# A change to a kernel

A Trainium2 kernel in raw Bass. Each change is traced through the code before it is run; then its result is given, and at the end why.

## The inputs

From the reference program:

~~~python
kernel_name = 'mk_seq_preln_d1_jaxref_r8_bb622b'
_drawn_inputs = setup_inputs
def setup_inputs(seed: int=0):
    np.random.seed(seed)
    _w = jnp.asarray
    def _L0_attn_setup():
        import jax, jax.numpy as jnp
        import numpy as np
        B, S, D, H = (4, 256, 128, 16)
        HD = D // H
        LN_EPS = 1e-05
        KERN_EPS = 1e-06
        def kernel_func(q, k):
            scores = jnp.einsum('bhqd,bhkd->bhqk', q, k) / jnp.sqrt(jnp.asarray(HD, q.dtype))
            w = jax.nn.relu(scores)
            return w / (jnp.sum(w, axis=-1, keepdims=True) + KERN_EPS)
        key = jax.random.key(seed)
        k1, k2, k3 = jax.random.split(key, 3)
        scale = 1.0 / np.sqrt(D)
        return {'x': jax.random.normal(k1, (B, S, D), dtype=jnp.float32), 'w_qkv': jax.random.normal(k2, (D, 3 * D), dtype=jnp.float32) * scale, 'w_out': jax.random.normal(k3, (D, D), dtype=jnp.float32) * scale, 'b_out': jnp.zeros((D,), dtype=jnp.float32), 'gamma': jnp.ones((D,), dtype=jnp.float32), 'beta': jnp.zeros((D,), dtype=jnp.float32)}
    _L0_attn_in = _L0_attn_setup()
    def _L0_ffn_setup():
        import jax, jax.numpy as jnp
        import numpy as np
        INPUT_SIZE = 128
        OUTPUT_SIZE = 128
        key = jax.random.key(seed)
        kx, kt, kp, ktn, kpn = jax.random.split(key, 5)
        x = jax.random.normal(kx, (8, 256, INPUT_SIZE), dtype=jnp.float32)
        theta = jax.random.normal(kt, (INPUT_SIZE, OUTPUT_SIZE), dtype=jnp.float32) * 0.02
        phi = jax.random.normal(kp, (INPUT_SIZE, OUTPUT_SIZE), dtype=jnp.float32) * 0.02
        theta_noise = jax.random.normal(ktn, (INPUT_SIZE, OUTPUT_SIZE), dtype=jnp.float32) * 0.01
        phi_noise = jax.random.normal(kpn, (INPUT_SIZE, OUTPUT_SIZE), dtype=jnp.float32) * 0.01
        return {'x': x, 'theta': theta, 'phi': phi, 'theta_noise': theta_noise, 'phi_noise': phi_noise}
    _L0_ffn_in = _L0_ffn_setup()
    _d = {'L0_attn_x': _L0_attn_in['x'], 'L0_attn_w_qkv': _L0_attn_in['w_qkv'], 'L0_attn_w_out': _L0_attn_in['w_out'], 'L0_attn_b_out': _L0_attn_in['b_out'], 'L0_attn_gamma': _L0_attn_in['gamma'], 'L0_attn_beta': _L0_attn_in['beta'], 'L0_ffn_theta': _L0_ffn_in['theta'], 'L0_ffn_phi': _L0_ffn_in['phi'], 'L0_ffn_theta_noise': _L0_ffn_in['theta_noise'], 'L0_ffn_phi_noise': _L0_ffn_in['phi_noise']}
    _x0 = _d['L0_attn_x']
    _d['L0_attn_x'] = jax.random.normal(jax.random.fold_in(jax.random.key(seed), 1), (1, 2048, 128), dtype=_x0.dtype)
    del _x0
    return _d
def setup_inputs(seed=0):
    import zlib
    import numpy as np
    out = dict(_drawn_inputs(seed))
    spreads = {'L0_attn_b_out': (0.0, 0.1), 'L0_attn_gamma': (1.0, 0.2), 'L0_attn_beta': (0.0, 0.1)}
    factors = {'L0_ffn_theta': 8.0, 'L0_ffn_theta_noise': 8.0}
    for name, (base, spread) in spreads.items():
        noise = np.random.default_rng([zlib.crc32(name.encode()), seed]).standard_normal(out[name].shape)
        drawn = base * np.exp(spread * noise) if base else spread * noise
        out[name] = jnp.asarray(drawn.astype(out[name].dtype))
    for name, factor in factors.items():
        out[name] = (out[name] * factor).astype(out[name].dtype)
    return out
~~~

## The kernel

This version passes the check below. Parts that the changes do not touch are left out, as marked.

~~~python
import math
from contextlib import ExitStack
import concourse.bass as bass
from concourse import mybir
F32 = mybir.dt.float32
F32R = mybir.dt.float32r
ALU = mybir.AluOpType
ACT = mybir.ActivationFunctionType
P = 128
S, D, H = 2048, 128, 16
HD = D // H
NT = S // P
TPC = 4
NC = NT // TPC
CW = TPC * P
G = 4
HPG = H // G
VW = 32
STEPS = G * NT
W_STEPS = 4
WARM_UP = 12
TAIL_WARM_UP = 20
PSUM_PAIRS = 3
LN_EPS = 1e-5
DEN_EPS = 1e-6 * math.sqrt(HD)
TWO_PI = 2 * math.pi
ROUND = 1.5 * 2.0**23
TWO_PI_PARTS = (6.28125, 0.0019340515136718750, TWO_PI - 6.28125 - 0.0019340515136718750)
PI_BELOW = 3.1415925
NORM_SEQ = 2
POST_SEQ = 7
class Own:
    def __init__(self, engine, sem, base=0):
        self.engine, self.sem, self.base, self.n = engine, sem, base, 0
    def later(self, instruction):
        self.n += 1
        instruction.then_inc(self.sem, 1)
    def wait(self):
        self.engine.wait_ge(self.sem, self.base + self.n)
    def __call__(self, instruction):
        self.later(instruction)
        self.wait()
def block_kernel(nc, x, w_qkv, w_out, b_out, gamma, beta, theta, phi, theta_noise, phi_noise, out):
    x_v = x.rearrange("o (p t) d -> p (o t) d", p=P)
    out_v = out.rearrange("o (p t) d -> p (o t) d", p=P)
    ctx = ExitStack()
    with ctx:
        def sb(name, shape, dt=F32):
            return ctx.enter_context(nc.sbuf_tensor(name, shape, dt))
        def sem(name):
            return ctx.enter_context(nc.semaphore(name))
        ident = sb("ident", [P, P])
        x_sb = sb("x_sb", [P, NT, D])
        xn = sb("xn", [P, NT, D])
        x_beta = sb("x_beta", [P, NT, D])
        xT = sb("xT", [P, NT * P])
        wqkv_sb = sb("wqkv_sb", [P, 3 * D])
        w3 = sb("w3", [P, 3, D])
# ... lines 59 to 66 left out
        k_rep = sb("k_rep", [P, G, S], F32R)
        q_rep = sb("q_rep", [P, G, CW], F32R)
        v_sb = sb("v_sb", [P, NT, H, VW])
        w_buf = sb("w_buf", [P, W_STEPS, HPG, CW])
        pv_sb = sb("pv_sb", [P, CW])
        den = sb("den", [P, TPC, HPG])
        o_sb = sb("o_sb", [P, TPC, D])
        oT = sb("oT", [P, CW])
        y = sb("y", [P, TPC, D])
        x1 = sb("x1", [P, TPC, D])
        x1T = sb("x1T", [P, CW])
        sq = sb("sq", [P, TPC, 2, D])
        mag = sb("mag", [P, TPC, D])
# ... lines 80 to 94 left out
        sc = [ctx.enter_context(nc.psum_tensor(f"sc{i}", [P, 2, CW], F32)) for i in range(PSUM_PAIRS)]
        pv = [ctx.enter_context(nc.psum_tensor(f"pv{i}", [P, CW], F32)) for i in range(2)]
# ... lines 97 to 134 left out
        ffn_w_ready = sem("ffn_w_ready")
        scores = [sem("scores_act"), sem("scores_dve")]
        relu = [sem("relu_act"), sem("relu_dve")]
        pv_done = sem("pv_done")
        pv_out = sem("pv_out")
# ... lines 140 to 159 left out
        def chunk(c):
            return bass.ds(c * TPC, TPC)
        class Part:
            def __init__(self, j, half=None):
                self.j, self.half = j, half
                self.n = j if half is None else j + half
                self.lo, self.tiles = (0, TPC) if half is None else (2 * half, 2)
                self.own = (post_own[half or 0], POST_SEQ * (0 if half else j))
                if half is None:
                    self.o_bank = self.y_bank = pv[1]
                    self.x1_bank = pv[0]
                else:
                    self.pv_bank, self.o_bank = sc[half][:, 0, :], sc[half][:, 1, :]
                    self.y_bank = sc[2][:, half, :]
                    self.x1_bank = self.pv_bank
            def sl(self):
                return slice(self.lo, self.lo + self.tiles)
            def cols(self):
                return slice(self.lo * P, (self.lo + self.tiles) * P)
            def all(self):
                return range(self.lo, self.lo + self.tiles)
            def rows(self):
                return bass.ds(self.j * TPC + self.lo, self.tiles)
            def pieces(self):
                if self.half is None:
                    return [(2 * self.j + i, range(2 * i, 2 * i + 2), pv[0]) for i in range(2)]
                return [(2 * (self.j + self.half) + i, range(self.lo + i, self.lo + i + 1), bank)
                        for i, bank in enumerate((self.o_bank, self.y_bank))]
        def row(v, d):
            return v[:, :].unsqueeze(1).to_broadcast([P, d, D])
        with nc.Block() as block:
            @block.sync
            def _(sp):
                def replicate_q(c, g):
                    for j in range(4):
                        src = q_lo if j % 2 else q_hi
                        sp.dma_start(
                            q_rep[j:P:4, g, :].bitcast(F32),
                            src[32 * g:32 * g + 32, bass.ds(c * CW, CW)].bitcast(F32),
                        ).then_inc(q_loaded[g], 16)
                def replicate_k(g, lo, n, done, parts=range(4)):
                    for j in parts:
                        src = k_lo if j // 2 else k_hi
                        sp.dma_start(
                            k_rep[j:P:4, g, lo:lo + n].bitcast(F32),
                            src[32 * g:32 * g + 32, lo:lo + n].bitcast(F32),
                        ).then_inc(done, 16)
                def store(part):
                    sp.wait_ge(x2_ready, part.n + 1 if part.half is None else part.j + 2 * part.half + 2)
                    sp.dma_start(out_v[:, part.rows(), :], x2[:, part.sl(), :]).then_inc(stored, 16)
                def next_queries(c, g):
                    if isinstance(c, int):
                        sp.wait_ge(q_lo_ready, c + 2)
                    for s in scores:
                        sp.wait_ge(s, STEPS * c + NT * (g + 1))
                    replicate_q(c + 1, g)
                sp.dma_start(x_sb[:, 0:TPC, :], x_v[:, 0:TPC, :]).then_inc(x_loaded[0], 16)
# ... lines 217 to 224 left out
                for c in range(NC):
                    sp.wait_ge(k_hi_ready, c + 1)
                    replicate_k(0, c * CW, CW, k0_loaded[c], (0, 1))
                    sp.wait_ge(k_lo_ready, c + 1)
                    replicate_k(0, c * CW, CW, k0_loaded[c], (2, 3))
                    if c == 0:
                        sp.wait_ge(q_lo_ready, 1)
                        for j in (1, 3):
                            sp.dma_start(q_rep[j:P:4, 0, :].bitcast(F32),
                                         q_lo[0:32, 0:CW].bitcast(F32)).then_inc(q_loaded[0], 16)
                for g in range(1, G):
                    replicate_q(0, g)
# ... lines 237 to 250 left out
            def _(pool):
# ... lines 252 to 259 left out
                def pad_v(g):
                    heads = slice(HPG * g, HPG * (g + 1))
                    nc.gpsimd.memset(v_sb[:, :, heads, HD + 1:VW], 0.0).then_inc(v_pad, 1)
                    nc.gpsimd.memset(v_sb[:, :, heads, HD:HD + 1], 1.0).then_inc(v_pad, 1)
                def means(c):
                    return mv[:, chunk(c), 0:1].to_broadcast([P, TPC, D])
                def normalise_x(c):
                    pool.wait_ge(rstd_ready, c + 1)
                    nc.gpsimd.tensor_tensor(xn[:, chunk(c), :], x_sb[:, chunk(c), :],
                                            means(c), ALU.subtract).then_inc(centred, 1)
                    pool.wait_ge(centred, c)
                    nc.gpsimd.tensor_tensor(xn[:, chunk(c), :], xn[:, chunk(c), :],
                                            rstd[:, chunk(c)].unsqueeze(2).to_broadcast([P, TPC, D]),
                                            ALU.mult).then_inc(xn_ready, 1)
# ... lines 274 to 276 left out
                for j in (0, 2):
                    pool.dma_start(q_rep[j:P:4, 0, :].bitcast(F32), q_hi[0:32, 0:CW].bitcast(F32)).then_inc(q_first, 16)
                normalise_x(2)
                normalise_x(3)
# ... lines 281 to 295 left out
                def mean_again(part):
                    pool.wait_ge(x1_ready, part.n + 1)
                    nc.gpsimd.tensor_tensor(x2[:, part.sl(), :], x1[:, part.sl(), :],
                                            mv[:, part.rows(), 0:1].to_broadcast([P, part.tiles, D]),
                                            ALU.add).then_inc(mean_back, 1)
                def finish(part):
                    mean_again(part)
                    for n, tiles, _ in part.pieces():
                        sl = slice(tiles.start, tiles.stop)
                        pool.wait_ge(sq_ready, n + 1)
                        nc.gpsimd.tensor_tensor(mag[:, sl, :], sq[:, sl, 0, :], sq[:, sl, 1, :],
                                                ALU.add).then_inc(sum_ready, 1)
                    pool.wait_ge(mag_ready, 2 * part.n + 2)
                    pool.wait_ge(mean_back, part.n + 1)
                    nc.gpsimd.tensor_tensor(x2[:, :, :], x2[:, :, :], mag[:, :, :], ALU.add).then_inc(x2_ready, 1)
# ... lines 311 to 320 left out
            def _(act):
                def root(c):
                    act.wait_ge(var_ready, c + 1)
                    nc.scalar.activation(rstd[:, chunk(c)], inv_var[:, chunk(c)], ACT.Sqrt).then_inc(rstd_ready, 1)
                def take_xT(c):
                    act.wait_ge(xT_done, c + 1)
                    nc.scalar.copy(xT[:, c * CW:(c + 1) * CW], xT_bank[c]).then_inc(xT_ready, 1)
                def take_k(c):
                    act.wait_ge(k_done, c + 1)
                    nc.scalar.copy(k_hi[:, c * CW:(c + 1) * CW], k_bank[c]).then_inc(k_hi_ready, 1)
                def take_q(c):
                    act.wait_ge(q_done, c + 1)
                    nc.scalar.copy(q_hi[:, c * CW:(c + 1) * CW], q_bank[c]).then_inc(q_hi_ready, 1)
                def take_v(c):
                    act.wait_ge(v_done, c + 1)
                    nc.scalar.copy(v_sb[:, chunk(c), :, 0:HD],
                                   v_bank[c].rearrange("p (t h d) -> p t h d", t=TPC, h=H)).then_inc(v_ready, 1)
                root(0)
                take_xT(0)
                root(1)
                take_k(0)
                take_q(0)
                root(2)
                take_xT(1)
                take_v(0)
                take_k(1)
                root(3)
                def relu_step(c, s):
                    act.wait_ge(scores[0], STEPS * c + s + 1)
                    nc.scalar.activation(w_buf[:, s % W_STEPS, 0:2, :], sc[2 * s % PSUM_PAIRS][:, :, :],
                                         ACT.Relu).then_inc(relu[0], 1)
                def take_pv(m, bank):
                    act.wait_ge(pv_done, m + 1)
                    if not isinstance(m, int) or m > 0:
                        act.wait_ge(pvT_done, m)
                    nc.scalar.copy(pv_sb[:, :], bank[:, :]).then_inc(pv_out, 1)
                def trig():
                    act.wait_ge(angles_ready, 1)
                    nc.scalar.activation(ffn_w[:, :, :], angles[:, 0:2, :], ACT.Sin).then_inc(trig_done, 1)
                def sqrt_table():
                    nc.scalar.activation(spare_act[:, :], rstd[:, 0:1], ACT.Sqrt)
                def take_oT(part):
                    act.wait_ge(oT_done, part.n + 1)
                    nc.scalar.copy(oT[:, part.cols()], part.o_bank[:, 0:part.tiles * P]).then_inc(oT_ready, 1)
                def post_root(part):
                    act.wait_ge(iv_ready[0], part.n + 1)
                    nc.scalar.activation(rs_p[:, part.sl()], iv_p[:, 0, part.sl()], ACT.Sqrt).then_inc(rs_ready, 1)
                def take_x1T(part):
                    act.wait_ge(x1T_done, part.n + 1)
                    nc.scalar.copy(x1T[:, part.cols()], part.x1_bank[:, 0:part.tiles * P]).then_inc(x1T_ready, 1)
                def square(part, i):
                    n, tiles, bank = part.pieces()[i]
                    act.wait_ge(ffn_done, n + 1)
                    nc.scalar.activation(sq[:, tiles.start:tiles.stop, :, :].rearrange("p t c d -> p (t c d)"),
                                         bank[:, 0:len(tiles) * 2 * D], ACT.Square).then_inc(sq_ready, 1)
                def magnitude(part, i):
                    n, tiles, _ = part.pieces()[i]
                    if i == 0:
                        act.wait_ge(iv_ready[1], part.n + 1)
                    act.wait_ge(sum_ready, n + 1)
                    for t in tiles:
                        last = nc.scalar.activation(mag[:, t, :], mag[:, t, :], ACT.Sqrt, scale=iv_p[:, 1, t:t + 1])
                    last.then_inc(mag_ready, 1)
                def after_pass(j):
                    part = Part(j)
                    return [((0, 6), lambda: take_oT(part)), ((0, 12), lambda: post_root(part)),
                            ((1, 5), lambda: take_x1T(part)),
                            ((1, 7), lambda: square(part, 0)), ((1, 9), lambda: square(part, 1)),
                            ((1, 11), lambda: magnitude(part, 0)), ((1, 13), lambda: magnitude(part, 1))]
                def run_pass(c, hooks):
                    for g in range(G):
                        for k in range(NT):
                            relu_step(c, NT * g + k)
                            if k == 1 and not (isinstance(c, int) and c == 0 and g == 0):
                                take_pv(G * c + g - 1, pv[(g + 1) % 2])
                            for at, hook in hooks:
                                if at == (g, k):
                                    hook()
                run_pass(0, [((0, 0), lambda: take_v(1)), ((0, 0), lambda: take_xT(2)), ((0, 2), lambda: take_xT(3)),
# ... lines 400 to 402 left out
                             ((3, 8), lambda: take_q(3)), ((2, 12), trig), ((3, 3), sqrt_table)])
                with act.Fori(1, NC) as c:
                    run_pass(c, after_pass(c - 1))
                halves = [Part(NC - 1, 0), Part(NC - 1, 1)]
                act.wait_ge(pv_done, G * NC)
                act.wait_ge(pvT_done, G * NC - 1)
                for part in halves:
                    nc.scalar.copy(pv_sb[:, part.cols()], pv[1][:, part.cols()]).then_inc(pv_out, 1)
# ... lines 411 to 413 left out
                for stage in (square, magnitude):
                    for part in halves:
                        stage(part, 0)
                        stage(part, 1)
            @block.vector
            def _(dve):
                own = Own(dve, ln_own)
                def statistics(c):
                    dve.wait_ge(x_loaded[c], 16)
                    for t in range(c * TPC, (c + 1) * TPC):
                        last = nc.vector.bn_stats(stats[:, t, :], x_sb[:, t, :])
                    own(last)
                    for t in range(c * TPC, (c + 1) * TPC):
                        last = nc.vector.bn_aggr(mv[:, t, :], stats[:, t, :])
                    own(last)
                    own(nc.vector.tensor_scalar_add(inv_var[:, chunk(c)], mv[:, chunk(c), 1], LN_EPS))
                    nc.vector.reciprocal(inv_var[:, chunk(c)], inv_var[:, chunk(c)]).then_inc(var_ready, 1)
                def normalise_x(c):
                    dve.wait_ge(rstd_ready, c + 1)
                    for t in range(c * TPC, (c + 1) * TPC):
                        last = nc.vector.tensor_scalar(xn[:, t, :], x_sb[:, t, :], mv[:, t, 0:1], rstd[:, t:t + 1],
                                                       ALU.subtract, ALU.mult)
                    last.then_inc(xn_ready, 1)
                def low_part(lo, hi, hi_ready, lo_ready, c, bank):
                    cols = slice(c * CW, (c + 1) * CW)
                    dve.wait_ge(hi_ready, c + 1)
                    nc.vector.tensor_tensor(lo[:, cols], bank, hi[:, cols].bitcast(F32),
                                            ALU.subtract).then_inc(lo_ready, 1)
                def take_k(c):
                    low_part(k_lo, k_hi, k_hi_ready, k_lo_ready, c, k_bank[c])
                def take_q(c):
                    low_part(q_lo, q_hi, q_hi_ready, q_lo_ready, c, q_bank[c])
                statistics(0)
                normalise_x(0)
                statistics(1)
                statistics(2)
                take_k(0)
                take_q(0)
                statistics(3)
                take_k(1)
                def relu_step(c, s):
                    dve.wait_ge(scores[1], STEPS * c + s + 1)
                    nc.vector.tensor_scalar(w_buf[:, s % W_STEPS, 2:4, :], sc[(2 * s + 1) % PSUM_PAIRS][:, :, :],
                                            0.0, None, ALU.max).then_inc(relu[1], 1)
                def normalise(m, bank, g, tiles=slice(0, TPC), c=None):
                    own = Own(dve, norm_own, NORM_SEQ * m)
                    n = tiles.stop - tiles.start
                    pvT = bank[:, 0:n * P].rearrange("p (t i v) -> p t i v", t=n, i=HPG)
                    dve.wait_ge(pvT_done, m + 1)
                    own(nc.vector.tensor_scalar_add(den[:, tiles, :], pvT[:, :, :, HD], DEN_EPS))
                    own(nc.vector.reciprocal(den[:, tiles, :], den[:, tiles, :]))
                    if g == 0 and not isinstance(c, int):
                        dve.wait_ge(oT_done, c)
                    nc.vector.tensor_tensor(
                        o_sb[:, tiles, 32 * g:32 * g + 32].rearrange("p t (i d) -> p t i d", i=HPG),
                        pvT[:, :, :, 0:HD], den[:, tiles, :].unsqueeze(3).to_broadcast([P, n, HPG, HD]),
                        ALU.mult).then_inc(normed, 1)
                def trig_angles(own):
                    both = angles[:, 0:2, :]
                    def add_noise():
                        dve.wait_ge(angles_loaded, 64)
                        own(nc.vector.tensor_tensor(both, both, angles[:, 2:4, :], ALU.add))
                    def in_turns():
                        nc.vector.tensor_scalar(turns[:, 0, :], angles[:, 0, :], 1 / TWO_PI, 0.25, ALU.mult, ALU.add)
                        own(nc.vector.tensor_scalar(turns[:, 1, :], angles[:, 1, :], 1 / TWO_PI, None, ALU.mult))
                    def whole_turns():
                        own(nc.vector.tensor_scalar_add(turns[:, :, :], turns[:, :, :], ROUND))
                        own(nc.vector.tensor_scalar_add(turns[:, :, :], turns[:, :, :], -ROUND))
                    def subtract(part):
                        own(nc.vector.scalar_tensor_tensor(out=both, in0=turns[:, :, :], scalar=-part, in1=both,
                                                           op0=ALU.mult, op1=ALU.add))
                    def clamp():
                        own(nc.vector.tensor_scalar_add(angles[:, 0, :], angles[:, 0, :], math.pi / 2))
                        nc.vector.tensor_scalar(both, both, PI_BELOW, -PI_BELOW, ALU.min,
                                                ALU.max).then_inc(angles_ready, 1)
                    return [add_noise, in_turns, whole_turns,
                            *(lambda part=part: subtract(part) for part in TWO_PI_PARTS), clamp]
                def residual(part):
                    dve.wait_ge(proj_done, part.n + 1)
                    nc.vector.tensor_tensor(
                        y[:, part.sl(), :],
                        part.y_bank[:, 0:part.tiles * P].rearrange("p (t d) -> p t d", t=part.tiles),
                        xn[:, part.rows(), :], ALU.add).then_inc(y_ready, 1)
                    dve.wait_ge(y_ready, part.n + 1)
                def post_stats(part, src):
                    for t in part.all():
                        last = nc.vector.bn_stats(stats_p[:, t, :], src[:, t, :])
                    part.chain(last)
                def post_inverse(part, norm):
                    nc.vector.memset(spare[:, :], 0.0)
                    for t in part.all():
                        last = nc.vector.bn_aggr(mv_p[:, t, :], stats_p[:, t, :])
                    part.chain(last)
                    part.chain(nc.vector.tensor_scalar_add(iv_p[:, norm, part.sl()], mv_p[:, part.sl(), 1], LN_EPS))
                    nc.vector.reciprocal(iv_p[:, norm, part.sl()],
                                         iv_p[:, norm, part.sl()]).then_inc(iv_ready[norm], 1)
                def times_gamma(part):
                    for t in part.all():
                        last = nc.vector.scalar_tensor_tensor(out=y[:, t, :], in0=y[:, t, :], scalar=mv_p[:, t, 0:1],
                                                              in1=gamma_b[:, :], op0=ALU.subtract, op1=ALU.mult)
                    part.chain.later(last)
                def first_residual(part):
                    dve.wait_ge(rs_ready, part.n + 1)
                    part.chain.wait()
                    for t in part.all():
                        last = nc.vector.scalar_tensor_tensor(
                            out=x1[:, t, :], in0=y[:, t, :], scalar=rs_p[:, t:t + 1],
                            in1=x_beta[:, bass.ds(part.j * TPC + t, 1), :].rearrange("p o d -> p (o d)"),
                            op0=ALU.mult, op1=ALU.add)
                    last.then_inc(x1_ready, 1)
                    dve.wait_ge(x1_ready, part.n + 1)
                def centre_ffn_w():
                    dve.wait_ge(means_done, 1)
                    both = ffn_w[:, :, :].rearrange("p c d -> p (c d)")
                    nc.vector.tensor_tensor(both, both, pv[0][:, 0:2 * D], ALU.subtract).then_inc(ffn_w_ready, 1)
                def start_chain(part):
                    part.chain = Own(dve, *part.own)
                    return part
                def after_pass(j):
                    part = start_chain(Part(j))
                    return [((0, 8), lambda: residual(part)), ((0, 9), lambda: post_stats(part, y)),
                            ((0, 10), lambda: post_inverse(part, 0)), ((0, 11), lambda: times_gamma(part)),
                            ((0, 13), lambda: first_residual(part)), ((0, 14), lambda: post_stats(part, x1)),
                            ((1, 1), lambda: post_inverse(part, 1)),
                            ((3, 0), lambda: dve.wait_ge(x2_ready, part.n + 1))]
                def run_pass(c, hooks):
                    for g in range(G):
                        for k in range(NT):
                            relu_step(c, NT * g + k)
                            if k == 3 and not (isinstance(c, int) and c == 0 and g == 0):
                                normalise(G * c + g - 1, pv[(g + 1) % 2], (g - 1) % G, c=c)
                            for at, hook in hooks:
                                if at == (g, k):
                                    hook()
                own = Own(dve, trig_own)
                run_pass(0, [((0, 4), lambda: take_k(2)), ((0, 6), lambda: take_k(3)),
                             ((1, 8), lambda: take_q(1)), ((2, 8), lambda: take_q(2)),
                             ((3, 8), lambda: take_q(3)), ((3, 13), centre_ffn_w)]
                         + [((1 + n // 8, 9 + n % 8 if n < 7 else n - 7), part)
                            for n, part in enumerate(trig_angles(own))])
                dve.wait_ge(xb_ready, 2 * NC)
                dve.wait_ge(consts_loaded, 64)
                with dve.Fori(1, NC) as c:
                    run_pass(c, after_pass(c - 1))
                halves = [start_chain(Part(NC - 1, 0)), start_chain(Part(NC - 1, 1))]
                def tail_sum(part, i):
                    n, (t,), _ = part.pieces()[i]
                    dve.wait_ge(sq_ready, n + 1)
                    nc.vector.tensor_tensor(mag[:, t, :], sq[:, t, 0, :], sq[:, t, 1, :],
                                            ALU.add).then_inc(sum_ready, 1)
                def tail_finish(part, i):
                    n, (t,), _ = part.pieces()[i]
                    if i == 0:
                        dve.wait_ge(mean_back, part.n + 1)
                    dve.wait_ge(mag_ready, n + 1)
                    nc.vector.tensor_tensor(x2[:, t, :], x2[:, t, :], mag[:, t, :], ALU.add).then_inc(x2_ready, 1)
                for part in halves:
                    normalise(G * NC - 1 + part.half, part.pv_bank, G - 1, part.sl())
                for stage in (residual, lambda p: post_stats(p, y), lambda p: post_inverse(p, 0), times_gamma,
                              first_residual, lambda p: post_stats(p, x1), lambda p: post_inverse(p, 1)):
                    for part in halves:
                        stage(part)
                dve.wait_ge(x2_ready, NC - 1)
                for stage in (tail_sum, tail_finish):
                    for part in halves:
# ... lines 579 to 581 left out
            def _(pe):
                def transpose_x(c):
                    pe.wait_ge(xn_ready, c + 1)
                    if c == 3:
                        pe.wait_ge(xT_ready, 3)
                    for t in range(TPC):
                        last = nc.tensor.transpose(xT_bank[c][:, t * P:(t + 1) * P], xn[:, c * TPC + t, :],
                                                   ident[:, :])
                    last.then_inc(xT_done, 1)
                def project_k(c):
                    if c == 2:
                        pe.wait_ge(xT_ready, 4)
                    elif c == 3:
                        pe.wait_ge(k_hi_ready, 3)
                        pe.wait_ge(k_lo_ready, 3)
                    else:
                        pe.wait_ge(xT_ready, c + 1)
                    nc.tensor.matmul(k_bank[c], w3[:, 1, :], xT[:, c * CW:(c + 1) * CW], start=True,
                                     stop=True).then_inc(k_done, 1)
                def project_q(c):
                    if c > 0:
                        pe.wait_ge(normed, c)
                    nc.tensor.matmul(q_bank[c], w3[:, 0, :], xT[:, c * CW:(c + 1) * CW], start=True,
                                     stop=True).then_inc(q_done, 1)
                def project_v(c):
                    if c == 2:
                        pe.wait_ge(k_hi_ready, 4)
                        pe.wait_ge(k_lo_ready, 4)
                    elif c == 3:
                        pe.wait_ge(v_ready, 3)
                    for t in range(TPC):
                        last = nc.tensor.matmul(v_bank[c][:, t * P:(t + 1) * P],
                                                xT[:, (c * TPC + t) * P:(c * TPC + t + 1) * P], w3[:, 2, :],
                                                start=True, stop=True)
                    last.then_inc(v_done, 1)
                def warm_up(n):
                    for _ in range(n):
                        nc.tensor.matmul(pv[0][:, 0:P], ident[:, :], ident[:, :], start=True, stop=True)
# ... lines 620 to 624 left out
                project_q(0)
                project_v(0)
                transpose_x(1)
                project_k(1)
                pe.wait_ge(q_lo_ready, 1)
                warm_up(WARM_UP // 2)
                def score_step(c, s):
                    g, k = divmod(s, NT)
                    first = isinstance(c, int) and c == 0
                    if k == 0:
                        if first and g == 0:
                            pe.wait_ge(q_first, 32)
                            pe.wait_ge(q_loaded[0], 32)
                        else:
                            pe.wait_ge(q_loaded[g], 64 * (c + 1) - (32 if g == 0 else 0))
                    if first and g == 0 and k % TPC == 0:
                        pe.wait_ge(k0_loaded[k // TPC], 64)
                    if first and g > 0 and k == 0:
                        pe.wait_ge(k_loaded[g], 64)
                    for half in range(2):
                        pair = 2 * s + half
                        buf = pair % PSUM_PAIRS
                        if pair >= PSUM_PAIRS:
                            user, back = pair - PSUM_PAIRS, 0
                        else:
                            user, back = next(p for p in range(2 * STEPS - 1, 0, -1) if p % PSUM_PAIRS == buf), 1
                        if not (first and back):
                            pe.wait_ge(relu[user % 2], STEPS * (c - back) + user // 2 + 1)
                        elif buf == 0:
                            pe.wait_ge(xT_ready, 2)
                        elif buf == 1:
                            pe.wait_ge(k_hi_ready, 2)
                            pe.wait_ge(k_lo_ready, 2)
                        else:
                            pe.wait_ge(v_ready, 1)
                        for i in (2 * half, 2 * half + 1):
                            rows = slice(32 * i, 32 * i + 32)
                            last = nc.tensor.matmul(sc[buf][:, i % 2, :], k_rep[rows, g, k * P:(k + 1) * P],
                                                    q_rep[rows, g, :], start=True, stop=True)
                        last.then_inc(scores[half], 1)
                def value_step(c, s):
                    g, k = divmod(s, NT)
                    first = isinstance(c, int) and c == 0
                    bank = pv[g % 2]
                    if k == 0:
                        if first:
                            pe.wait_ge(v_pad, 2 * (g + 1))
                        if not first or g >= 2:
                            pe.wait_ge(normed, G * c + g - 1)
                        if first and g == 1:
                            pe.wait_ge(v_ready, NC)
                        if first and g >= 2:
                            pe.wait_ge(q_lo_ready, g)
                        if not first and g == 0:
                            pe.wait_ge(q_lo_ready, NC)
                        if not first and g == 1:
                            pe.wait_ge(y_ready, c)
                        if not first and g == 2:
                            pe.wait_ge(sq_ready, 2 * c)
                    if first and g == 0 and k % TPC == 0:
                        pe.wait_ge(v_ready, max(2, k // TPC + 1))
                    for i in (1, 2, 3, 0):
                        if i in (1, 2):
                            pe.wait_ge(relu[i // 2], STEPS * c + s + 1)
                        last = nc.tensor.matmul(bank[32 * i:32 * i + 32, :], v_sb[:, k, HPG * g + i, :],
                                                w_buf[:, s % W_STEPS, i, :], start=(k == 0), stop=(k == NT - 1))
                    if k == NT - 1:
                        last.then_inc(pv_done, 1)
                def transpose_tiles(bank, src, tiles, done):
                    for n, t in enumerate(tiles):
                        last = nc.tensor.transpose(bank[:, n * P:(n + 1) * P], src(t), ident[:, :])
                    last.then_inc(done, 1)
                def transpose_pv(m, bank, tiles=range(TPC)):
                    pe.wait_ge(pv_out, m + 1)
                    transpose_tiles(bank, lambda t: pv_sb[:, t * P:(t + 1) * P], tiles, pvT_done)
                def transpose_o(part):
                    pe.wait_ge(normed, G * part.j + G + (part.half or 0))
                    transpose_tiles(part.o_bank, lambda t: o_sb[:, t, :], part.all(), oT_done)
                def project_out(part):
                    pe.wait_ge(oT_ready, part.n + 1)
                    for n, t in enumerate(part.all()):
                        last = nc.tensor.matmul(part.y_bank[:, n * P:(n + 1) * P], oT[:, t * P:(t + 1) * P],
                                                wout_sb[:, :], start=True, stop=True)
                    last.then_inc(proj_done, 1)
                def transpose_x1(part):
                    pe.wait_ge(x1_ready, part.n + 1)
                    if part.half is None:
                        pe.wait_ge(normed, G * part.j + G + 1)
                    transpose_tiles(part.x1_bank, lambda t: x1[:, t, :], part.all(), x1T_done)
                def ffn_means():
                    pe.wait_ge(averager_ready, 1)
                    pe.wait_ge(trig_done, 1)
                    pe.wait_ge(q_hi_ready, NC)
                    pe.wait_ge(q_lo_ready, NC)
                    nc.tensor.matmul(pv[0][:, 0:2 * D], averager[:, :], ffn_w[:, :, :].rearrange("p c d -> p (c d)"),
                                     start=True, stop=True).then_inc(means_done, 1)
                def ffn(part, i):
                    n, tiles, bank = part.pieces()[i]
                    if i == 0:
                        pe.wait_ge(x1T_ready, part.n + 1)
                    elif part.half is None:
                        pe.wait_ge(sq_ready, n)
                    for m, t in enumerate(tiles):
                        last = nc.tensor.matmul(bank[:, m * 2 * D:(m + 1) * 2 * D], x1T[:, t * P:(t + 1) * P],
                                                ffn_w[:, :, :].rearrange("p c d -> p (c d)"), start=True, stop=True)
                    last.then_inc(ffn_done, 1)
                def after_pass(j):
                    part = Part(j)
                    return [((0, 5), lambda: transpose_o(part)), ((0, 7), lambda: project_out(part)),
                            ((1, 4), lambda: transpose_x1(part)), ((1, 6), lambda: ffn(part, 0)),
                            ((1, 8), lambda: ffn(part, 1))]
                def run_pass(c, hooks):
                    for s in range(STEPS):
                        score_step(c, s)
                        if s == 0:
                            if isinstance(c, int) and c == 0:
                                project_v(1)
                                transpose_x(2)
                            else:
                                value_step(c - 1, STEPS - 1)
                            continue
                        g, k = divmod(s - 1, NT)
                        if k == 2 and not (isinstance(c, int) and c == 0 and g == 0):
                            transpose_pv(G * c + g - 1, pv[(g + 1) % 2])
                        for at, hook in hooks:
                            if at == (g, k):
                                hook()
                        value_step(c, s - 1)
                run_pass(0, [((0, 1), lambda: transpose_x(3)), ((0, 3), lambda: project_k(2)),
                             ((0, 5), lambda: project_k(3)), ((0, 7), lambda: project_v(2)),
                             ((0, 9), lambda: project_v(3))]
                         + [((c, 7), lambda c=c: project_q(c)) for c in range(1, NC)] + [((3, 11), ffn_means)])
                pe.wait_ge(consts_loaded, 64)
                pe.wait_ge(ffn_w_ready, 1)
                with pe.Fori(1, NC) as c:
                    run_pass(c, after_pass(c - 1))
                value_step(NC - 1, STEPS - 1)
                halves = [Part(NC - 1, 0), Part(NC - 1, 1)]
                for part in halves:
                    transpose_pv(G * NC - 1 + part.half, part.pv_bank, part.all())
                for stage in (transpose_o, project_out):
                    for part in halves:
                        stage(part)
                warm_up(TAIL_WARM_UP)
                for part in halves:
                    transpose_x1(part)
                for part in halves:
                    ffn(part, 0)
                    ffn(part, 1)
_INS = ["x", "w_qkv", "w_out", "b_out", "gamma", "beta", "theta", "phi", "theta_noise", "phi_noise"]
def kernel(**inputs):
    import numpy as np
    import concourse.bacc as bacc
    from concourse.bass_utils import run_bass_kernel_spmd
    nc = bacc.Bacc("TRN2", target_bir_lowering=False, num_devices=1)
    arrays, args = {}, []
    for name in _INS:
        full = ("L0_attn_" if name in _INS[:6] else "L0_ffn_") + name
        a = np.ascontiguousarray(inputs[full])
        arrays[f"{name}_dram"] = a
        args.append(nc.dram_tensor(f"{name}_dram", a.shape, mybir.dt.from_np(a.dtype), kind="ExternalInput").ap())
    args.append(nc.dram_tensor("out_dram", (1, S, D), F32, kind="ExternalOutput").ap())
    block_kernel(nc, *args)
    r = run_bass_kernel_spmd(nc, [arrays], core_ids=[0])
    return r.results[0]["out_dram"]
~~~

## The check

Each version is built for the chip and then run in the instruction-level simulator with its race detector on. The run must end, and the outputs must be finite and agree with the reference within bounds. A version can fail by a data race, a semaphore race, a deadlock, NaN or inf, wrong values, a read of memory that it has not written, or a refusal by the build. The simulator fills memory that was never written with NaN and refuses most reads of bytes that still belong to an earlier tile.

## Change 1, to the kernel above

~~~diff
--- before.py
+++ after.py
@@ -21,6 +21,9 @@
 WARM_UP = 12
 TAIL_WARM_UP = 20
 PSUM_PAIRS = 3
+LAG = 2
+LATE_ACT = 640
+TURN = 2 * (2 * NT + 4)
 LN_EPS = 1e-5
 DEN_EPS = 1e-6 * math.sqrt(HD)
 TWO_PI = 2 * math.pi
@@ -185,6 +188,15 @@
                     return [(2 * self.j + i, range(2 * i, 2 * i + 2), pv[0]) for i in range(2)]
                 return [(2 * (self.j + self.half) + i, range(self.lo + i, self.lo + i + 1), bank)
                         for i, bank in enumerate((self.o_bank, self.y_bank))]
+        def pair_bank(pair):
+            return (pair if pair < TURN else pair + 1) % PSUM_PAIRS
+        def last_user(pair):
+            before = [p for p in range(pair) if pair_bank(p) == pair_bank(pair)]
+            if before:
+                return before[-1], 0
+            return [p for p in range(2 * STEPS) if pair_bank(p) == pair_bank(pair)][-1], 1
+        def flat(tile):
+            return tile.rearrange("p i q -> p (i q)")
         def row(v, d):
             return v[:, :].unsqueeze(1).to_broadcast([P, d, D])
         with nc.Block() as block:
@@ -346,9 +358,12 @@
                 take_k(1)
                 root(3)
                 def relu_step(c, s):
+                    early, late = sc[pair_bank(2 * s)], sc[pair_bank(2 * s + 1)]
                     act.wait_ge(scores[0], STEPS * c + s + 1)
-                    nc.scalar.activation(w_buf[:, s % W_STEPS, 0:2, :], sc[2 * s % PSUM_PAIRS][:, :, :],
-                                         ACT.Relu).then_inc(relu[0], 1)
+                    nc.scalar.activation(w_buf[:, s % W_STEPS, 0, :], early[:, 0, :], ACT.Relu).then_inc(relu[0], 1)
+                    act.wait_ge(scores[1], STEPS * c + s + 1)
+                    nc.scalar.activation(flat(w_buf[:, s % W_STEPS, 2:4, :])[:, 0:LATE_ACT],
+                                         flat(late[:, :, :])[:, 0:LATE_ACT], ACT.Relu).then_inc(relu[0], 1)
                 def take_pv(m, bank):
                     act.wait_ge(pv_done, m + 1)
                     if not isinstance(m, int) or m > 0:
@@ -452,8 +467,13 @@
                 statistics(3)
                 take_k(1)
                 def relu_step(c, s):
+                    early, late = sc[pair_bank(2 * s)], sc[pair_bank(2 * s + 1)]
+                    dve.wait_ge(scores[0], STEPS * c + s + 1)
+                    nc.vector.tensor_scalar(w_buf[:, s % W_STEPS, 1, :], early[:, 1, :],
+                                            0.0, None, ALU.max).then_inc(relu[1], 1)
                     dve.wait_ge(scores[1], STEPS * c + s + 1)
-                    nc.vector.tensor_scalar(w_buf[:, s % W_STEPS, 2:4, :], sc[(2 * s + 1) % PSUM_PAIRS][:, :, :],
+                    nc.vector.tensor_scalar(flat(w_buf[:, s % W_STEPS, 2:4, :])[:, LATE_ACT:2 * CW],
+                                            flat(late[:, :, :])[:, LATE_ACT:2 * CW],
                                             0.0, None, ALU.max).then_inc(relu[1], 1)
                 def normalise(m, bank, g, tiles=slice(0, TPC), c=None):
                     own = Own(dve, norm_own, NORM_SEQ * m)
@@ -643,13 +663,11 @@
                         pe.wait_ge(k_loaded[g], 64)
                     for half in range(2):
                         pair = 2 * s + half
-                        buf = pair % PSUM_PAIRS
-                        if pair >= PSUM_PAIRS:
-                            user, back = pair - PSUM_PAIRS, 0
-                        else:
-                            user, back = next(p for p in range(2 * STEPS - 1, 0, -1) if p % PSUM_PAIRS == buf), 1
+                        buf = pair_bank(pair)
+                        user, back = last_user(pair)
                         if not (first and back):
-                            pe.wait_ge(relu[user % 2], STEPS * (c - back) + user // 2 + 1)
+                            pe.wait_ge(relu[0], 2 * STEPS * (c - back) + user + 1)
+                            pe.wait_ge(relu[1], 2 * STEPS * (c - back) + user + 1)
                         elif buf == 0:
                             pe.wait_ge(xT_ready, 2)
                         elif buf == 1:
@@ -683,9 +701,9 @@
                             pe.wait_ge(sq_ready, 2 * c)
                     if first and g == 0 and k % TPC == 0:
                         pe.wait_ge(v_ready, max(2, k // TPC + 1))
-                    for i in (1, 2, 3, 0):
-                        if i in (1, 2):
-                            pe.wait_ge(relu[i // 2], STEPS * c + s + 1)
+                    pe.wait_ge(relu[0], 2 * STEPS * c + 2 * (s + 1))
+                    pe.wait_ge(relu[1], 2 * STEPS * c + 2 * (s + 1))
+                    for i in range(HPG):
                         last = nc.tensor.matmul(bank[32 * i:32 * i + 32, :], v_sb[:, k, HPG * g + i, :],
                                                 w_buf[:, s % W_STEPS, i, :], start=(k == 0), stop=(k == NT - 1))
                     if k == NT - 1:
@@ -736,20 +754,22 @@
                 def run_pass(c, hooks):
                     for s in range(STEPS):
                         score_step(c, s)
-                        if s == 0:
-                            if isinstance(c, int) and c == 0:
+                        if s < LAG:
+                            if not (isinstance(c, int) and c == 0):
+                                value_step(c - 1, STEPS - LAG + s)
+                            elif s == 0:
                                 project_v(1)
                                 transpose_x(2)
-                            else:
-                                value_step(c - 1, STEPS - 1)
-                            continue
+                            if s == 0:
+                                continue
                         g, k = divmod(s - 1, NT)
                         if k == 2 and not (isinstance(c, int) and c == 0 and g == 0):
                             transpose_pv(G * c + g - 1, pv[(g + 1) % 2])
                         for at, hook in hooks:
                             if at == (g, k):
                                 hook()
-                        value_step(c, s - 1)
+                        if s >= LAG:
+                            value_step(c, s - LAG)
                 run_pass(0, [((0, 1), lambda: transpose_x(3)), ((0, 3), lambda: project_k(2)),
                              ((0, 5), lambda: project_k(3)), ((0, 7), lambda: project_v(2)),
                              ((0, 9), lambda: project_v(3))]
@@ -758,7 +778,8 @@
                 pe.wait_ge(ffn_w_ready, 1)
                 with pe.Fori(1, NC) as c:
                     run_pass(c, after_pass(c - 1))
-                value_step(NC - 1, STEPS - 1)
+                for s in range(STEPS - LAG, STEPS):
+                    value_step(NC - 1, s)
                 halves = [Part(NC - 1, 0), Part(NC - 1, 1)]
                 for part in halves:
                     transpose_pv(G * NC - 1 + part.half, part.pv_bank, part.all())
~~~

### Trace

1. The hunks, in diff order.
   - Constants `LAG`, `LATE_ACT`, `TURN` are added. `TURN` = 2·(32+4) = 72.
   - Helpers `pair_bank`, `last_user`, `flat` are added. `pair_bank` maps a pair (0 to 127) to one of the three `sc` tensors.
   - ACT `relu_step`: one op becomes two, on `early[:, 0, :]` and on columns 0:640 of the flattened `late`. There are two increments of `relu[0]` per step.
   - DVE `relu_step`: one op becomes two, on `early[:, 1, :]` and on columns 640:1024 of `late`. There are two increments of `relu[1]` per step.
   - `score_step`: `buf` and `user` come from the helpers, and both `relu` semaphores are waited on.
   - `value_step`: both `relu` waits come first, and the heads run in order 0 to 3.
   - PE `run_pass` and the tail: values trail scores by 2 steps instead of 1.

2. Bank rotation. Pairs 69, 70, 71 give banks 0, 1, 2. Pair 72 gives 73 % 3 = 1, 73 gives 2, 74 gives 0, 75 gives 1. So pair 72 reuses the bank of 70, 73 that of 71, 74 that of 69 and 75 that of 72. At the end, 125, 126, 127 give 0, 1, 2, so the next pass's pairs 0, 1, 2 take `back` = 1 with users 125, 126, 127. The helper's two searches return exactly these numbers. In pass 0 the first three pairs still meet the `buf == 0/1/else` waits, with unchanged banks 0, 1, 2.

3. Counts on `relu`. Each engine increments once for pair 2s and once for pair 2s+1, so pair u is finished at 128c + u + 1 on each semaphore. The PE waits `2 * STEPS * (c - back) + user + 1` on both. For pair 0 in pass 1 that is 126, for pair 3 in pass 0 it is 1, and for pair 73 it is 72. `value_step` waits 128c + 2(s+1): 2 for s=0 and 128 for s=63. Each semaphore has increments from one engine only, whose queue is strict FIFO, so no other increment can meet a wait. No old-style count remains in the printed lines, and the `scores` counts that `next_queries` uses stay at one per half per step.

4. Is a `w_buf` slot overwritten before its reader is done, now that values lag by 2? Step s writes slot s % 4, last read by `value_step(s-4)`. The PE issues that after `score_step(s-2)` and before `score_step(s-1)`. Every write waits for `scores[0]` or `scores[1]` at s+1, raised by a later matmul. The Trainium skill's TensorE page states that matmuls start and complete in program order, so the reads are over. At a pass start, step 0 of pass 1 writes slot 0, whose reader was value step 60. That was issued at s=62, before `score_step(1, 0)`. The suspicion closes.

5. Who writes each `w_buf` byte? Head 0 is ACT and head 1 is DVE. Heads 2 and 3 flatten to 1024 columns: ACT takes 0:640 and DVE 640:1024. The parts are disjoint and cover everything, and `value_step` waits for both engines before any head.

6. Can the later values close a cycle? Value step 16g+15 is issued at PE step 16g+17, after that step's scores. Those need pairs up to 16g+16's early part, which both engines reach before their hooks. ACT's `take_pv` follows its relu step 16(g+1)+1, and those scores precede the value step, so `pv_done` arrives. `transpose_pv` sits at PE step 16(g+1)+3 and needs `pv_out`. ACT gives that before its step +2, and the scores of +3 need only pairs of +1 and the early pair of +2. DVE's `normalise` at k=3 follows scores +3, after which the PE issues the transpose. At the turn, step 36 needs all of step 35, and DVE's hook there lies after its step 35 op. No cycle appears.

7. Do the delayed values clash with users of `pv`? In pass 0, `value_step(0)` runs at s=2 after `transpose_x(3)`. It waits `v_ready` 2, and `project_v(1)` was issued at s=0. Values 8 and 12 need `v_ready` 3 and 4; their projections stand at s=8 and s=10, before those values. Group 1's first value at s=18 waits `y_ready`, whose `project_out` is at s=8. Group 2's waits `sq_ready` 2c, with the ffn pieces at s=23 and 25. `ffn_means` at s=60 uses `pv[0]` while group 3 values use `pv[1]`. Where the setup banks lie is left out, but the same gates still guard each group's first value.

8. Tail. After the loop, values 62 and 63 run, and each waits for both relu counts, the last at 128·4 per engine. The halves' reuse of `sc[0]`, `sc[1]`, `sc[2]` therefore follows the last relu reads. This closes.

9. Operands. `flat` merges two adjacent contiguous dims, so the slices are plain runs. The outputs are fp32 in SBUF, and ACT and DVE may both read PSUM. The old ops already read both banks of a pair in one instruction. No new partition step appears.

10. PSUM banks of the two relu reads. `sc{i}` is `[P, 2, CW]` F32: CW = 512 columns of 4 bytes is 2048 bytes, so index 0 fills one bank and index 1 the next. In the early pair ACT reads index 0 and DVE index 1: separate banks. In the late pair ACT's `[:, 0:LATE_ACT]` covers columns 0 to 639, all of index 0 plus 128 columns of index 1. DVE's `[:, LATE_ACT:2 * CW]` covers 640 to 1023, all in index 1. The bytes are disjoint, but the bank and all four quadrants are shared.

11. Does a line order these two reads? Both wait for `scores[1]` at `STEPS * c + s + 1`, the same increment. ACT waits for nothing from DVE in `relu_step`, nor DVE for `relu[0]`. The PE only waits for both afterwards. The early ops are of equal width, so both late reads can be ready together, on each of 256 steps. The Trainium skill's PSUM page counts two engines on one bank and quadrant in the same cycle as a collision, ScalarE read against VectorE read and disjoint columns included, with wrong data for the readers. The removed form gave each engine a whole pair, so this overlap is new.

12. Weighing. Rotation, counts, slots, progress and the tail close on quoted lines. The open place is step 11: two unordered engine accesses to one bank. It is met from pass 0, step 0. The remaining doubt is whether the check's detector counts two reads at disjoint columns as a conflict, since no byte there is written. Its class B names bank conflicts, so the forecast is a failure by a PSUM bank conflict, with a real chance of a pass if only byte overlap or writes count.

Verdict before the run: it fails with a data race (chance of passing: 42 in 100).

### Result

The version failed with a data race.

~~~text
PsumBankConflict: PSUM bank conflict (core 0): Activation READ(sc1) and the earlier DVE READ(sc1) both use PSUM bank 3, partitions 0-31, and nothing orders them: the earlier instruction is DVE instruction #49 and engine Activation is only synchronized with DVE instructions through #47.
Prior Instruction I-1196 : DVE TensorScalarPtr wait:S[scores_dve]>=1 out=[dt.float32@w_buf_set+1664:[[8192, 128], [1, 384]]] in=[dt.float32@sc1_set+640:[[1024, 128], [1, 384]], 0] op0=AluOpType.max reverse0=False op1=AluOpType.bypass reverse1=False apply_transpose=False is_tensor_scalar_addr=False is_scalar_tensor_tensor=False is_tensor_tensor_scan=False negate_second_output=False  update:S[relu_dve]++1
Current Instruction I-366 : ACT Activation wait:S[scores_dve]>=1 out=[dt.float32@w_buf_set+1024:[[8192, 128], [1, 640]]] in=[dt.float32@sc1_set:[[1024, 128], [1, 640]], 0, 1, 0] func=ActivationFunctionType.Relu  update:S[relu_act]++1
~~~

## Trying a fix

Steps 10 and 11 found it: the unordered pair is Activation's 640-column READ(sc1) and DVE's READ at sc1_set+640, meeting in PSUM bank 3. A repair must keep each engine in one bank; a cut at CW needs no added wait, and the early reads already split there.

~~~diff
--- before.py
+++ after.py
@@ -23,5 +23,5 @@
 PSUM_PAIRS = 3
 LAG = 2
-LATE_ACT = 640
+LATE_ACT = CW
 TURN = 2 * (2 * NT + 4)
 LN_EPS = 1e-5
~~~

With LATE_ACT at 512, ACT reads only index 0 of the late pair and DVE only index 1, so they use separate banks in every step. Their outputs become heads 2 and 3 exactly, still covering all 1024 columns. No semaphore count changes. The remaining risk is a second fault that the first step hid, in the lag of 2, the rotation at pair 72 or a setup bank on a left-out line; the recounted waits make that unlikely. Chance of passing: 88 in 100.

The patched version passed the check.

The run confirms that the cut at `CW` clears the conflict and that no second fault shows in this check; the patched version was not run on a chip. The patch cures the fault without an added wait. It gives up the uneven 640/384 share. "A repair must keep each engine in one bank" is too strong: an order between the two reads would also serve. The lag and the rotation ran only together, so neither is proven alone.

## Why change 1 failed

The rule comes from the message and from the Trainium skill's PSUM page: two engines on one bank and quadrant need an order, even for reads of disjoint columns. The original kernel gave each engine a whole pair.

Results on a chip can be wrong when the reads overlap in time: that page measured such collisions raising an error, with colliding readers mostly getting wrong data. This kernel on a chip is not run.

The trace in hindsight. The forecast was right. Step 11 decided it, on the bank arithmetic of step 10, and step 12 placed the first case at pass 0, step 0, where the message has it. One clause of step 12 is unsupported: the check as printed has no "class B" and does not name bank conflicts. The recounts hold: users 125, 126, 127 at the pass start, waits of 126, 1 and 72 in step 3, and 256 steps in all. Step 7 rested partly on left-out setup banks and said so; the patched version keeps its order of values and passed. Step 6's "DVE's hook there" leaves the hook unnamed, but `normalise` at g = 2, k = 3 comes right after DVE's step 35 and fits it. The first result settles the doubt of step 12: the check counts two reads at disjoint columns of one bank.

To carry over. When a PSUM read is split by columns between ScalarE and VectorE, convert the split point to bytes and check that it falls on a 2 KiB bank boundary, or that something orders the two reads; disjoint columns do not suffice. The same holds for writes, and for TensorE's writes against either engine, wherever two engines meet in one bank and quadrant.
